# A change to a kernel

A Trainium2 kernel in Tile. Each change is traced through the code before it is run; then its result is given, and at the end why.

## The inputs

From the reference program:

~~~python
kernel_name = 'mk_seq_postln_d2_jaxref_r8_ea76f7'
~~~

The reference program's inputs, by name, type and shape:

~~~text
L0_attn_inputs: float32 [4, 512, 128]
L0_attn_ln_gamma: float32 [128]
L0_attn_ln_beta: float32 [128]
L0_attn_Wq: float32 [16, 16]
L0_attn_bq: float32 [16]
L0_attn_Wk: float32 [16, 16]
L0_attn_bk: float32 [16]
L0_attn_Wv: float32 [16, 16]
L0_attn_bv: float32 [16]
L0_attn_Wp: float32 [16, 16]
L0_attn_u_bias: float32 [8, 16]
L0_attn_v_bias: float32 [8, 16]
L0_attn_Wo: float32 [128, 128]
L0_attn_bo: float32 [128]
L0_ffn_rms_w: float32 [128]
L0_ffn_gate_w: float32 [8, 128]
L0_ffn_W1: float32 [8, 128, 512]
L0_ffn_b1: float32 [8, 512]
L0_ffn_W2: float32 [8, 512, 128]
L0_ffn_b2: float32 [8, 128]
L1_attn_W_in: float32 [128, 512]
L1_attn_b_in: float32 [512]
L1_attn_conv_w: float32 [256, 1, 3]
L1_attn_conv_b: float32 [256]
L1_attn_Wa: float32 [256, 256]
L1_attn_ba: float32 [256]
L1_attn_Wb: float32 [256, 256]
L1_attn_bb: float32 [256]
L1_attn_Wc: float32 [256, 256]
L1_attn_bc: float32 [256]
L1_attn_Wo: float32 [256, 128]
L1_attn_bo: float32 [128]
L1_attn_gamma: float32 [128]
L1_attn_beta: float32 [128]
L1_ffn_router_w: float32 [128, 14]
L1_ffn_w1: float32 [14, 128, 256]
L1_ffn_b1: float32 [14, 256]
L1_ffn_w2: float32 [14, 256, 128]
L1_ffn_b2: float32 [14, 128]
~~~

## The kernel

This version passes the check below. Parts that the changes do not touch are left out, as marked.

~~~python
import math
from contextlib import ExitStack
import numpy as np
import concourse.bass as bass
import concourse.tile as tile
from concourse import mybir
from concourse.masks import make_identity
from concourse._compat import with_exitstack
F32 = mybir.dt.float32
U32 = mybir.dt.uint32
I32 = mybir.dt.int32
AF = mybir.ActivationFunctionType
ALU = mybir.AluOpType
AX = mybir.AxisListType
P = 128
B, S, D = 4, 512, 128
H, DH = 8, 16
NT = S // P
NG = 2
E0, F0 = 8, 512
E1, F1 = 14, 256
INNER = 256
GROUPS = ((0, 1), (2, 3))
GT = len(GROUPS[0]) * NT
NOV = GT - 1
_COLS = {}
def _col_layout():
    at = 0
    for name, n in (
        ("ln_gamma", 1), ("ln_beta", 1), ("bq", 1), ("u", 1), ("v", 1), ("bk", NG), ("rms_w", 1),
        ("b_in", 4), ("conv_w", 6), ("conv_b", 2), ("ba", 2), ("bb", 2), ("bc", 2),
        ("gamma", 1), ("beta", 1), ("b1_0", E0 * F0 // P), ("b1_1", E1 * F1 // P),
        ("gate", E0), ("router", E1),
    ):
        _COLS[name] = (at, n)
        at += n
    return at
NCOLS = _col_layout()
W_BDQT, W_RHS, W_BDK, W_BDV, W_WO = 0, 1, 7, 9, 10
NW = 12
R_BO0, R_BV, R_BO1 = 0, 1, 2
T_LA, T_LB, T_RA, T_RB, T_PE = 0, 1, 2, 3, 4
@with_exitstack
def tile_kernel(ctx: ExitStack, tc: tile.TileContext, x, wpack, cols, rows, tabs, b2bd0, b2bd1,
                W1_0, W2_0, W_in, Wabc, Wo1, W1_1, W2_1, out):
    nc = tc.nc
    const = ctx.enter_context(tc.tile_pool(name="const", bufs=1))
    keep = ctx.enter_context(tc.tile_pool(name="keep", bufs=B))
    keep2 = ctx.enter_context(tc.tile_pool(name="keep2", bufs=2))
    small = ctx.enter_context(tc.tile_pool(name="small", bufs=3))
    psum = ctx.enter_context(tc.tile_pool(name="psum", bufs=2, space=bass.MemoryType.PSUM))
    attn_ctx = ExitStack()
    ap1 = attn_ctx.enter_context(tc.tile_pool(name="ap1", bufs=1))
    ap2 = attn_ctx.enter_context(tc.tile_pool(name="ap2", bufs=2))
    ap3 = attn_ctx.enter_context(tc.tile_pool(name="ap3", bufs=3))
    def ps(tag, name):
        return psum.tile([P, 512], F32, tag=tag, name=name)
    xs = [keep.tile([P, NT, D], F32, tag="xs", name=f"xs{b}") for b in range(B)]
    def load_x(b):
        nc.sync.dma_start(xs[b], x[b].rearrange("(n p) d -> p n d", p=P))
    load_x(0)
    colt = const.tile([P, NCOLS], F32, name="colt")
    nc.sync.dma_start(colt, cols)
    wp = ap1.tile([P, NW, P], F32, name="wp")
    nc.sync.dma_start(wp, wpack.rearrange("p (n d) -> p n d", d=P))
    tab = ap1.tile([P, NG, 5, S], F32, name="tab")
    for g in range(NG):
        nc.sync.dma_start(tab[:, g], tabs[g])
    rowt = const.tile([P, 3, D], F32, name="rowt")
# ... lines 70 to 72 left out
    b2t0 = const.tile([P, NT * D], F32, name="b2t0")
    nc.sync.dma_start(b2t0, b2bd0)
    w1t0 = const.tile([P, E0, F0], F32, name="w1t0")
    w2t0 = const.tile([P, E0, F0 // P, D], F32, name="w2t0")
# ... lines 77 to 79 left out
    wint = const.tile([P, 2 * INNER], F32, name="wint")
    nc.sync.dma_start(wint, W_in)
    wabct = const.tile([P, 3, 2, INNER], F32, name="wabct")
    for i, w in enumerate(Wabc):
        nc.sync.dma_start(wabct[:, i], w.rearrange("(c p) f -> p c f", p=P))
    wo1t = const.tile([P, 2, D], F32, name="wo1t")
    nc.sync.dma_start(wo1t, Wo1.rearrange("(c p) d -> p c d", p=P))
    def col(name, i=0):
        at = _COLS[name][0] + i
        return colt[:, at : at + 1]
    def colr(name):
        at, n = _COLS[name]
        return colt[:, at : at + n]
    ident = const.tile([P, P], F32, name="ident")
    make_identity(nc, ident)
    eps5 = const.tile([P, 1], F32, name="eps5")
    nc.gpsimd.memset(eps5, 1e-5)
    eps6 = const.tile([P, 1], F32, name="eps6")
    nc.gpsimd.memset(eps6, 1e-6)
    low = const.tile([P, P], F32, name="low")
    nc.gpsimd.memset(low, 1.0)
    nc.gpsimd.affine_select(out=low, in_=low, compare_op=ALU.is_ge, fill=0.0, base=0,
                            pattern=[[-1, P]], channel_multiplier=1)
    nxt = const.tile([P, P + 1], F32, name="nxt")
    nc.gpsimd.memset(nxt, 0.0)
    nc.gpsimd.affine_select(out=nxt, in_=nxt, compare_op=ALU.not_equal, fill=1.0, base=1,
                            pattern=[[-1, P + 1]], channel_multiplier=1)
    tri = const.tile([P, P], F32, name="tri")
    nc.gpsimd.memset(tri, 1.0)
    nc.gpsimd.affine_select(out=tri, in_=tri, compare_op=ALU.is_ge, fill=0.0, base=0,
                            pattern=[[1, P]], channel_multiplier=-1)
    ones = const.tile([P, P], F32, name="ones")
    nc.gpsimd.memset(ones, 1.0)
    def counting(name, pattern, base=0, channel_multiplier=0):
        shape = [P, *(n for _, n in pattern)]
        whole = const.tile(shape, I32, name=f"{name}i")
        nc.gpsimd.iota(whole, pattern=pattern, base=base, channel_multiplier=channel_multiplier)
        t = const.tile(shape, F32, name=name)
        nc.gpsimd.tensor_copy(t, whole)
        return t
    row = counting("row", [[0, 1]], channel_multiplier=1)
# ... lines 121 to 129 left out
    zero = const.tile([P, 3, D], F32, name="zero")
# ... lines 131 to 137 left out
    def rsqrt_of(src, n, eps, scale, name):
        root = small.tile([P, n], F32, tag=f"root{n}", name=f"root_{name}")
        nc.scalar.activation(root, src, AF.Sqrt, bias=eps, scale=scale)
        rstd = small.tile([P, n], F32, tag=f"rstd{n}", name=f"rstd_{name}")
        nc.vector.reciprocal(rstd, root)
        return rstd
    def normalize(dst, src, name):
        st = small.tile([P, NT, 6], F32, tag="st", name=f"st_{name}")
        mv = small.tile([P, NT, 2], F32, tag="mv", name=f"mv_{name}")
        for n in range(NT):
            nc.vector.bn_stats(st[:, n, :], src[:, n, :])
        for n in range(NT):
            nc.vector.bn_aggr(mv[:, n, :], st[:, n, :])
        rstd = rsqrt_of(mv[:, :, 1], NT, eps5, 1.0, name)
        for n in range(NT):
            nc.vector.tensor_scalar(dst[:, n, :], src[:, n, :], mv[:, n, 0:1], rstd[:, n : n + 1],
                                    ALU.subtract, ALU.mult)
    def transposed(src, tag, name):
        pt = ps(tag, name)
        for n in range(NT):
            nc.tensor.transpose(pt[:, n * P : (n + 1) * P], src[:, n, :], ident)
        return pt
    def over(ap, n_e):
        return ap.unsqueeze(2).to_broadcast([P, NT, n_e])
    chosen, shares, slots, extra = {}, {}, {}, {}
    def route(xT, weights, n_e, b2t, base, b, layer):
        nm = f"{layer}_{b}"
        gr, at = b // len(GROUPS[0]), b % len(GROUPS[0]) * NT
        if at == 0:
            chosen[layer, gr] = keep2.tile([P, GT, n_e], F32, tag=f"chosen{layer}", name=f"chosen{nm}")
        mine = chosen[layer, gr][:, at : at + NT, :]
        pl = ps("p3", f"pl{nm}")
        lg = pl[:, : NT * n_e].rearrange("p (n e) -> p n e", e=n_e)
        for n in range(NT):
            nc.tensor.matmul(lg[:, n, :], lhsT=xT[:, n * P : (n + 1) * P], rhs=weights, start=True, stop=True)
        mx = small.tile([P, NT], F32, tag="mx", name=f"mx{nm}")
        nc.vector.tensor_reduce(mx, lg, AX.X, ALU.max)
        eq = small.tile([P, NT, n_e], F32, tag=f"eq{n_e}", name=f"eq{nm}")
        nc.vector.tensor_tensor(eq, lg, over(mx, n_e), ALU.is_equal)
        ex = small.tile([P, NT, n_e], F32, tag=f"ex{n_e}", name=f"ex{nm}")
# ... lines 178 to 180 left out
        first = small.tile([P, NT], F32, tag="first", name=f"first{nm}")
        nc.vector.tensor_reduce(first, eq, AX.X, ALU.max)
        nc.vector.tensor_tensor(mine, eq, over(first, n_e), ALU.is_equal)
        sm = small.tile([P, NT], F32, tag="sm", name=f"sm{nm}")
        nc.vector.tensor_reduce(sm, ex, AX.X, ALU.add)
        share = keep.tile([P, NT], F32, tag=f"share{layer}", name=f"share{nm}")
        nc.vector.reciprocal(share, sm)
        shares[layer, b] = share
        w = small.tile([P, NT, 32], F32, tag="w", name=f"w{nm}")
        nc.gpsimd.memset(w, 0.0)
        nc.vector.tensor_tensor(w[:, :, :n_e], mine, over(share, n_e), ALU.mult)
        pw = ps("p3", f"pw{nm}")
        nc.tensor.transpose(pw[:, :P], w.rearrange("p n e -> p (n e)"), ident)
        wT = small.tile([P, P], F32, tag="wT", name=f"wT{nm}")
        nc.scalar.copy(wT, pw[:, :P])
        pb = ps("p3", f"pb{nm}")
        nc.tensor.matmul(pb, lhsT=wT, rhs=b2t, start=True, stop=True)
        return base, pb
    def add_b2(base, pb):
        flat = base.rearrange("p n d -> p (n d)")
        nc.vector.tensor_tensor(flat, pb, flat, ALU.add)
    def dispatch(gr, rows_of, n_e, n_f, b1, layer):
        nm = f"{layer}_{gr}"
        nf = n_f // P
        eq = chosen[layer, gr]
        cum = small.tile([P, GT + 1, n_e], F32, tag=f"cum{layer}", name=f"cum{nm}")
# ... lines 207 to 209 left out
        pc = ps("p3", f"cnt{nm}")
        nc.tensor.matmul(pc[:, :n_e], lhsT=ones, rhs=cum[:, GT, :], start=True, stop=True)
        pr_ = ps("p3", f"rank{nm}")
        flat = pr_[:, : GT * n_e]
        nc.tensor.matmul(flat, lhsT=tri, rhs=eq.rearrange("p n e -> p (n e)"), start=True, stop=False)
        nc.tensor.matmul(flat, lhsT=ones, rhs=cum[:, :GT, :].rearrange("p n e -> p (n e)"), start=False, stop=True)
        rank = flat.rearrange("p (n e) -> p n e", e=n_e)
        more = small.tile([P, n_e, NOV], F32, tag=f"more{layer}", name=f"more{nm}")
        nc.vector.tensor_tensor(more, pc[:, :n_e].unsqueeze(2).to_broadcast([P, n_e, NOV]), over_[n_e], ALU.is_gt)
        nb = small.tile([P, n_e], F32, tag=f"nb{layer}", name=f"nb{nm}")
        nc.vector.tensor_reduce(nb, more, AX.X, ALU.add)
        end = small.tile([P, n_e], F32, tag=f"end{layer}", name=f"end{nm}")
        nc.vector.tensor_tensor_scan(end, ones[:, :n_e], nb, 0.0, ALU.mult, ALU.add)
        begin = small.tile([P, n_e], F32, tag=f"begin{layer}", name=f"begin{nm}")
        nc.vector.tensor_tensor(begin, end, nb, ALU.subtract)
        jump = small.tile([P, n_e], F32, tag=f"jump{layer}", name=f"jump{nm}")
        nc.vector.scalar_tensor_tensor(jump, begin, float(P), slot1[n_e], ALU.mult, ALU.add)
        far = small.tile([P, GT, n_e], F32, tag=f"far{layer}", name=f"far{nm}")
# ... lines 228 to 232 left out
        slot = small.tile([P, GT], F32, tag="slot", name=f"slot{nm}")
        nc.vector.tensor_reduce(slot, far, AX.X, ALU.add)
        at = keep2.tile([P, GT], I32, tag=f"at{layer}", name=f"at{nm}")
# ... lines 236 to 246 left out
        past = small.tile([P, NOV, n_e], F32, tag=f"past{layer}", name=f"past{nm}")
        nc.vector.tensor_tensor(past, end.unsqueeze(1).to_broadcast([P, NOV, n_e]), block[n_e], ALU.is_le)
        who = small.tile([P, NOV], F32, tag="who", name=f"who{nm}")
        nc.vector.tensor_reduce(who, past, AX.X, ALU.add)
        nc.vector.tensor_scalar(who, who, float(n_e - 1), None, ALU.min)
        idx = keep2.tile([P, 1 + nf, NOV], I32, tag=f"idx{layer}", name=f"idx{nm}")
        nc.vector.tensor_scalar(idx[:, 0, :], who, float(P), row, ALU.mult, ALU.add)
        whole = small.tile([P, NOV], F32, tag="whole", name=f"whole{nm}")
# ... lines 255 to 258 left out
        pick = small.tile([P, NOV, n_e], F32, tag=f"past{layer}", name=f"pick{nm}")
        nc.vector.tensor_tensor(pick, ramps[n_e].unsqueeze(1).to_broadcast([P, NOV, n_e]),
                                who.unsqueeze(2).to_broadcast([P, NOV, n_e]), ALU.is_equal)
        b1x = keep2.tile([P, NOV, nf], F32, tag=f"b1x{layer}", name=f"b1x{nm}")
        all_b1 = colr(b1).rearrange("p (e c) -> p c e", c=nf)
        for c in range(nf):
            one_b1 = small.tile([P, NOV, n_e], F32, tag=f"oneb1_{layer}", name=f"oneb1_{nm}_{c}")
# ... lines 266 to 268 left out
    wq = ap1.tile([P, NG, 4, P], F32, name="wq")
    qb = ap1.tile([P, NG, 2], F32, name="qb")
    bqu = ap1.tile([P, 1], F32, name="bqu")
    bqv = ap1.tile([P, 1], F32, name="bqv")
    nc.vector.tensor_tensor(bqu, col("bq"), col("u"), ALU.add)
    nc.vector.tensor_tensor(bqv, col("bq"), col("v"), ALU.add)
    for g in range(NG):
        pw = ps("p0", f"pwq{g}")
        nc.tensor.matmul(pw[:, : 3 * P], lhsT=wp[:, W_BDQT, :],
                         rhs=wp[:, W_RHS + 3 * g : W_RHS + 3 * g + 3, :].rearrange("p n d -> p (n d)"),
                         start=True, stop=True)
        nc.vector.tensor_copy(wq[:, g, 0:3, :].rearrange("p n d -> p (n d)"), pw[:, : 3 * P])
        nc.vector.tensor_tensor(wq[:, g, 3, :], wq[:, g, 0, :], wq[:, g, 1, :], ALU.add)
        pb = ps("p1", f"pqb{g}")
        nc.tensor.matmul(pb[:, 0:1], lhsT=wp[:, W_RHS + 3 * g, :], rhs=bqu, start=True, stop=False)
        nc.tensor.matmul(pb[:, 0:1], lhsT=wp[:, W_RHS + 3 * g + 1, :], rhs=bqv, start=False, stop=True)
        nc.tensor.matmul(pb[:, 1:2], lhsT=wp[:, W_RHS + 3 * g + 2, :], rhs=bqv, start=True, stop=True)
        nc.vector.tensor_copy(qb[:, g, :], pb[:, 0:2])
    def attn_prep(b):
        xh = ap2.tile([P, NT, D], F32, tag="xh", name=f"xh{b}")
        normalize(xh, xs[b], f"a{b}")
        yield
        xnT = ap2.tile([P, S + 1], F32, tag="xnT", name=f"xnT{b}")
        nc.gpsimd.memset(xnT[:, S : S + 1], 0.0)
        pt = transposed(xh, "p3", f"pxn{b}")
        nc.scalar.activation(xnT[:, :S], pt, AF.Identity, bias=col("ln_beta"), scale=col("ln_gamma"))
        xb = ap2.tile([P, NT, D], F32, tag="xb", name=f"xb{b}")
        for n in range(NT):
            nc.gpsimd.tensor_tensor(xb[:, n, :], xs[b][:, n, :], rowt[:, R_BO0, :], ALU.add)
        QL = ap2.tile([P, NG, S], F32, tag="QL", name=f"QL{b}")
        QR = ap2.tile([P, NG, S], F32, tag="QR", name=f"QR{b}")
        K = ap2.tile([P, NG, S], F32, tag="K", name=f"K{b}")
        V = ap2.tile([P, NT, H, 2 * DH], F32, tag="V", name=f"V{b}")
        nc.gpsimd.memset(V, 0.0)
        yield
        for g in range(NG):
            for side, dst in ((0, QL), (1, QR)):
                nm = f"{b}_{g}_{side}"
                pa = ps("p3", f"pqa{nm}")
                if side == 0:
                    nc.tensor.matmul(pa, lhsT=wq[:, g, 3, :], rhs=xnT[:, 0:S], start=True, stop=True)
                else:
                    nc.tensor.matmul(pa, lhsT=wq[:, g, 0, :], rhs=xnT[:, 0:S], start=True, stop=False)
                    nc.tensor.matmul(pa, lhsT=wq[:, g, 1, :], rhs=xnT[:, 1 : S + 1], start=False, stop=True)
                t1 = ap2.tile([P, S], F32, tag="t1", name=f"t1{nm}")
                nc.vector.scalar_tensor_tensor(t1, pa, qb[:, g, 0:1], tab[:, g, T_LA + 2 * side, :], ALU.add, ALU.mult)
                pb = ps("p3", f"pqb{nm}")
                nc.tensor.matmul(pb, lhsT=wq[:, g, 2, :], rhs=xnT[:, side : S + side], start=True, stop=True)
                t2 = ap2.tile([P, S], F32, tag="t2", name=f"t2{nm}")
                nc.vector.scalar_tensor_tensor(t2, pb, qb[:, g, 1:2], tab[:, g, T_LB + 2 * side, :], ALU.add, ALU.mult)
                nc.gpsimd.tensor_tensor(dst[:, g, :], t1, t2, ALU.add)
                yield
            pk = ps("p3", f"pk{b}_{g}")
            nc.tensor.matmul(pk, lhsT=wp[:, W_BDK + g, :], rhs=xnT[:, 0:S], start=True, stop=True)
            nc.vector.scalar_tensor_tensor(K[:, g, :], pk, col("bk", g), tab[:, g, T_PE, :], ALU.add, ALU.add)
            yield
        pv = ps("p3", f"pv{b}")
        for n in range(NT):
            nc.tensor.matmul(pv[:, n * P : (n + 1) * P], lhsT=xnT[:, n * P : (n + 1) * P], rhs=wp[:, W_BDV, :],
                             start=True, stop=True)
        for n in range(NT):
            nc.vector.tensor_tensor(V[:, n, :, :DH], pv[:, n * P : (n + 1) * P].rearrange("p (h d) -> p h d", d=DH),
                                    rowt[:, R_BV, :].rearrange("p (h d) -> p h d", d=DH), ALU.add)
        prepared[b] = (QL, QR, K, V, xb)
    prepared = {}
    x1, xf_of, xfT = {}, {}, {}
    def scores(b, t, h):
        QL, QR, K, _, _ = prepared[b]
        g, j = h // 4, 32 * (h % 4)
        rows_ = slice(j, j + 32)
        q = slice(t * P, (t + 1) * P)
        nm = f"{b}_{t}_{h}"
        c0 = t * P
        main = ps("p0", f"main{nm}")
        aux = ps("p1", f"aux{nm}")
        wd = min(P + 1, S - c0)
        if t > 0:
            nc.tensor.matmul(main[:, :c0], lhsT=QL[rows_, g, q], rhs=K[rows_, g, :c0], start=True, stop=True)
        nc.tensor.matmul(main[:, c0:], lhsT=QR[rows_, g, q], rhs=K[rows_, g, c0:], start=True, stop=True)
        nc.tensor.matmul(aux[:, :P], lhsT=QL[rows_, g, q], rhs=K[rows_, g, c0 : c0 + P], start=True, stop=True)
        nc.tensor.matmul(aux[:, P : P + wd], lhsT=QL[j : j + DH, g, q], rhs=K[j : j + DH, g, c0 : c0 + wd],
                         start=True, stop=True)
        nc.vector.copy_predicated(main[:, c0 : c0 + P], low.bitcast(U32), aux[:, :P])
        nc.vector.copy_predicated(main[:, c0 : c0 + wd], nxt[:, :wd].bitcast(U32), aux[:, P : P + wd])
        nmax = small.tile([P, 1], F32, tag="nmax", name=f"nmax{nm}")
        nc.vector.tensor_reduce(nmax, main, AX.X, ALU.max, negate=True)
        pr = ap3.tile([P, S], F32, tag="pr", name=f"pr{nm}")
        sm = small.tile([P, 1], F32, tag="rowsum", name=f"rowsum{nm}")
        nc.scalar.activation(pr, main, AF.Exp, bias=nmax, accum_out=sm)
        rinv = small.tile([P, 1], F32, tag="rinv", name=f"rinv{nm}")
        nc.vector.reciprocal(rinv, sm)
        pn = ap3.tile([P, S], F32, tag="pn", name=f"pn{nm}")
        nc.gpsimd.tensor_scalar(pn, pr, rinv, 1.0, ALU.mult, ALU.mult)
        return pn
    def flip(b, t, h, pn):
        nm = f"{b}_{t}_{h}"
        ptr = ps("p2", f"ptr{nm}")
        for c in range(NT):
            nc.tensor.transpose(ptr[:, c * P : (c + 1) * P], pn[:, c * P : (c + 1) * P], ident)
        prT = ap3.tile([P, NT, P], F32, tag="prT", name=f"prT{nm}")
        nc.scalar.copy(prT.rearrange("p c q -> p (c q)"), ptr)
        return prT
    ctxs, xrs = {}, {}
    def values(b, t, h, prT):
        V = prepared[b][3]
        if h == 0:
            ctxs[b, t] = ps("p3", f"ctx{b}_{t}")
        g, j = h // 4, 32 * (h % 4)
        for c in range(NT):
            nc.tensor.matmul(ctxs[b, t][j : j + 32, g * P : (g + 1) * P], lhsT=V[:, c, h, :], rhs=prT[:, c, :],
                             start=(c == 0), stop=(c == NT - 1))
        if h == H - 1:
            project(b, t)
    def project(b, t):
        nm = f"{b}_{t}"
        xb = prepared[b][4]
        cT = ap2.tile([P, NG, P], F32, tag="cT", name=f"cT{nm}")
        nc.scalar.copy(cT.rearrange("p g q -> p (g q)"), ctxs[b, t][:, : NG * P])
        po = ps("p3", f"po{nm}")
        for g in range(NG):
            nc.tensor.matmul(po[:, :D], lhsT=cT[:, g, :], rhs=wp[:, W_WO + g, :], start=(g == 0), stop=(g == NG - 1))
        if t == 0:
            xrs[b] = ap2.tile([P, NT, D], F32, tag="xr", name=f"xr{b}")
        nc.vector.tensor_tensor(xrs[b][:, t, :], po[:, :D], xb[:, t, :], ALU.add)
    def attn_end(b):
        x1[b] = keep.tile([P, NT, D], F32, tag="x1", name=f"x1_{b}")
        normalize(x1[b], xrs[b], f"b{b}")
        ms = small.tile([P, NT], F32, tag="ms", name=f"ms{b}")
        sq = ap2.tile([P, D], F32, tag="sq", name=f"sq{b}")
        for n in range(NT):
            nc.scalar.activation(sq, x1[b][:, n, :], AF.Square, accum_out=ms[:, n : n + 1])
        rr = rsqrt_of(ms, NT, eps6, 1.0 / D, f"r{b}")
        xf = keep2.tile([P, NT, D], F32, tag="xf", name=f"xf{b}")
        xf_of[b] = xf
        for n in range(NT):
            nc.vector.tensor_scalar(xf[:, n, :], x1[b][:, n, :], rr[:, n : n + 1], None, ALU.mult)
        yield
        pt = transposed(xf, "p3", f"pxf{b}")
        xfT[b] = keep2.tile([P, S], F32, tag="xfT", name=f"xfT{b}")
        nc.scalar.activation(xfT[b], pt, AF.Identity, scale=col("rms_w"))
        yield
        after = route(xfT[b], colr("gate"), E0, b2t0, x1[b], b, 0)
        yield
        if b == GROUPS[b // len(GROUPS[0])][-1]:
            dispatch(b // len(GROUPS[0]), xf_of, E0, F0, "b1_0", 0)
        add_b2(*after)
    def drain(gen):
        for _ in gen:
            pass
    drain(attn_prep(0))
    steps = [(b, t, h) for b in range(B) for t in range(NT) for h in range(H)]
    side = []
    probs, flipped = {}, {}
    for k in range(len(steps) + 3):
        if k < len(steps):
            b, t, h = steps[k]
            if t == 1 and h == 0:
                if b > 0:
                    side.append(attn_end(b - 1))
                if b + 1 < B:
                    side.append(attn_prep(b + 1))
            probs[k] = scores(b, t, h)
        if 0 <= k - 2 < len(steps):
            flipped[k - 2] = flip(*steps[k - 2], probs.pop(k - 2))
        if k >= 3:
            values(*steps[k - 3], flipped.pop(k - 3))
        if side and next(side[0], "end") == "end":
            side.pop(0)
    for gen in side:
        drain(gen)
    drain(attn_end(B - 1))
    attn_ctx.close()
    mid = ctx.enter_context(tc.tile_pool(name="mid", bufs=2))
    one = ctx.enter_context(tc.tile_pool(name="one", bufs=1))
    dyn = ctx.enter_context(tc.tile_pool(name="dyn", bufs=3))
    late = ctx.enter_context(tc.tile_pool(name="late", bufs=B))
    b2t1 = one.tile([P, NT * D], F32, name="b2t1")
    nc.sync.dma_start(b2t1, b2bd1)
    w1t1 = one.tile([P, E1, F1], F32, name="w1t1")
    w2t1 = one.tile([P, E1, F1 // P, D], F32, name="w2t1")
# ... lines 449 to 451 left out
    x2, x3, x3T, res = {}, {}, {}, {}
    def experts(gr, layer, w1t, w2t, W1, W2, n_e, n_f, b1, func, scale):
        nf = n_f // P
        nblocks = n_e + NOV
        nm = f"{layer}_{gr}"
# ... lines 457 to 459 left out
        def take(i):
            wd = dyn.tile([P, 2 * n_f], F32, tag="wd", name=f"wd{nm}_{i}")
            parts = [(wd[:, :n_f], W1r, 0, n_e * P)]
            parts += [(wd[:, n_f + c * D : n_f + (c + 1) * D], W2r, 1 + c, n_e * n_f) for c in range(nf)]
            for to, of, k, n in parts:
                nc.gpsimd.indirect_dma_start(
                    out=to, out_offset=None, in_=of,
                    in_offset=bass.IndirectOffsetOnAxis(ap=idx[:, k, i : i + 1], axis=0),
                    bounds_check=n - 1, oob_is_err=False)
            extras[i] = wd
        def w1_of(j, fc):
            at = slice(fc * P, (fc + 1) * P)
            return w1t[:, j, at] if j < n_e else extras[j - n_e][:, at]
        def w2_of(j, fc):
            return w2t[:, j, fc, :] if j < n_e else extras[j - n_e][:, n_f + fc * D : n_f + (fc + 1) * D]
        sets = [range(k, min(k + 4, nblocks)) for k in range(0, nblocks, 4)]
        xts, ys, hs = {}, {}, {}
        def fetch(s):
            js = sets[s]
            rows_ = mid.tile([P, 4, D], F32, tag="rows", name=f"rows{nm}_{s}")
            nc.sync.dma_start(rows_[:, : len(js), :],
                              sent[layer, gr][js[0] * P : (js[-1] + 1) * P].rearrange("(n p) d -> p n d", p=P))
            pt = ps("p3", f"pxs{nm}_{s}")
            for n in range(len(js)):
                nc.tensor.transpose(pt[:, n * P : (n + 1) * P], rows_[:, n, :], ident)
            xt = mid.tile([P, 4 * P], F32, tag="xt", name=f"xt{nm}_{s}")
            if scale is None:
# ... lines 487 to 490 left out
        def up(j):
            xt = xts[j // 4]
            ph = ps(("p0", "p1")[j % 2], f"ph{nm}_{j}")
            for fc in range(nf):
                nc.tensor.matmul(ph[:, fc * P : (fc + 1) * P], lhsT=w1_of(j, fc),
                                 rhs=xt[:, j % 4 * P : (j % 4 + 1) * P], start=True, stop=True)
            hb = mid.tile([P, nf, P], F32, tag="hb", name=f"hb{nm}_{j}")
            bias = colr(b1)[:, j * nf : (j + 1) * nf] if j < n_e else b1x[:, j - n_e, :]
            nc.vector.tensor_tensor(hb, ph[:, : nf * P].rearrange("p (c t) -> p c t", t=P),
                                    bias.unsqueeze(2).to_broadcast([P, nf, P]), ALU.add)
            nc.scalar.activation(hb, hb, func)
            hs[j] = hb
        def down(j):
            hT = hs.pop(j)
            py = ps("p2", f"py{nm}_{j}")
            for fc in range(nf):
                nc.tensor.matmul(py[:, :D], lhsT=hT[:, fc, :], rhs=w2_of(j, fc), start=(fc == 0), stop=(fc == nf - 1))
            if j % 4 == 0:
                ys[j // 4] = mid.tile([P, 4, D], F32, tag="ys", name=f"ys{nm}_{j}")
            y = ys[j // 4]
            nc.vector.tensor_copy(y[:, j % 4, :], py[:, :D])
            js = sets[j // 4]
            if j == js[-1]:
                nc.sync.dma_start(made[layer, gr][js[0] * P : (j + 1) * P].rearrange("(n p) d -> p n d", p=P),
                                  y[:, : len(js), :])
# ... lines 516 to 527 left out
    def collect(b, layer, base):
        gr, at = b // len(GROUPS[0]), b % len(GROUPS[0]) * NT
        back = mid.tile([P, NT, D], F32, tag="back", name=f"back{layer}_{b}")
        for n in range(NT):
            nc.gpsimd.indirect_dma_start(
                out=back[:, n, :], out_offset=None, in_=made[layer, gr][:, :],
                in_offset=bass.IndirectOffsetOnAxis(ap=slots[layer, gr][:, at + n : at + n + 1], axis=0),
                bounds_check=n_slots[layer] * P - 1, oob_is_err=False)
        for n in range(NT):
            nc.vector.scalar_tensor_tensor(base[:, n, :], back[:, n, :], shares[layer, b][:, n : n + 1],
                                           base[:, n, :], ALU.mult, ALU.add)
    def recurrence(b):
        xh = mid.tile([P, NT, D], F32, tag="gxh", name=f"gxh{b}")
        normalize(xh, x2[b], f"g{b}")
        xb = mid.tile([P, NT, D], F32, tag="gxb", name=f"gxb{b}")
        nc.vector.scalar_tensor_tensor(xb, x2[b], 2.0, rowt[:, R_BO1, :].unsqueeze(1).to_broadcast([P, NT, D]),
                                       ALU.mult, ALU.add)
        yield
        pt = transposed(xh, "p3", f"pgx{b}")
        xnT = mid.tile([P, S], F32, tag="gxnT", name=f"gxnT{b}")
        nc.vector.tensor_scalar(xnT, pt, col("gamma"), col("beta"), ALU.mult, ALU.add)
        yield
        pp = one.tile([P, 2, S + 2], F32, tag="pp", name=f"pp{b}")
        cv = one.tile([P, 2, S], F32, tag="cv", name=f"cv{b}")
        sg = one.tile([P, 2, S], F32, tag="sg", name=f"sg{b}")
        u = one.tile([P, 2, S], F32, tag="u", name=f"u{b}")
        for i in range(2):
            nc.gpsimd.memset(pp[:, i, 0:2], 0.0)
            pj = ps("p3", f"pj{b}_{i}")
            nc.tensor.matmul(pj, lhsT=wint[:, i * P : (i + 1) * P], rhs=xnT, start=True, stop=True)
            nc.vector.tensor_scalar(pp[:, i, 2:], pj, col("b_in", i), None, ALU.add)
            nc.vector.tensor_scalar(cv[:, i, :], pp[:, i, 2:], col("conv_w", 3 * i + 2), col("conv_b", i),
                                    ALU.mult, ALU.add)
            for k in (1, 0):
                nc.vector.scalar_tensor_tensor(cv[:, i, :], pp[:, i, k : k + S], col("conv_w", 3 * i + k),
                                               cv[:, i, :], ALU.mult, ALU.add)
        yield
        for i in range(2):
            pj = ps("p3", f"pg{b}_{i}")
            nc.tensor.matmul(pj, lhsT=wint[:, (2 + i) * P : (3 + i) * P], rhs=xnT, start=True, stop=True)
            nc.scalar.activation(sg[:, i, :], pj, AF.Sigmoid, bias=col("b_in", 2 + i))
            nc.scalar.activation(u[:, i, :], cv[:, i, :], AF.Sigmoid)
            nc.vector.tensor_tensor(u[:, i, :], u[:, i, :], cv[:, i, :], ALU.mult)
# ... lines 571 to 573 left out
        for k, (name, func) in enumerate((("ba", AF.Sigmoid), ("bb", AF.Sigmoid), ("bc", AF.Tanh))):
            gt = one.tile([P, 2, S], F32, tag=f"gt{k}", name=f"gt{k}_{b}")
            for i in range(2):
                pa = ps("p3", f"pa{k}_{b}_{i}")
                for kc in range(2):
                    nc.tensor.matmul(pa, lhsT=wabct[:, k, kc, i * P : (i + 1) * P], rhs=u[:, kc, :],
                                     start=(kc == 0), stop=(kc == 1))
                nc.scalar.activation(gt[:, i, :], pa, func, bias=col(name, i))
            gates.append(gt)
        ga, gb, gc = gates
        for i in range(2):
            nc.vector.tensor_tensor(gb[:, i, :], gb[:, i, :], u[:, i, :], ALU.mult)
            nc.vector.tensor_tensor_scan(cv[:, i, :], ga[:, i, :], gb[:, i, :], 0.0, ALU.mult, ALU.add)
            nc.vector.tensor_tensor(gc[:, i, :], gc[:, i, :], cv[:, i, :], ALU.mult)
            nc.vector.tensor_tensor(gc[:, i, :], gc[:, i, :], u[:, i, :], ALU.add)
        yield
        po = ps("p3", f"pgo{b}")
        for n in range(NT):
            for kc in range(2):
                nc.tensor.matmul(po[:, n * P : (n + 1) * P], lhsT=gc[:, kc, n * P : (n + 1) * P], rhs=wo1t[:, kc, :],
                                 start=(kc == 0), stop=(kc == 1))
        flat = xb.rearrange("p n d -> p (n d)")
        nc.vector.tensor_tensor(flat, po, flat, ALU.add)
        x3[b] = keep.tile([P, NT, D], F32, tag="x1", name=f"x3_{b}")
        normalize(x3[b], xb, f"h{b}")
        yield
        pt = transposed(x3[b], "p3", f"px3{b}")
        x3T[b] = keep2.tile([P, S], F32, tag="xfT", name=f"x3T{b}")
        nc.vector.tensor_copy(x3T[b], pt)
        yield
        after = route(x3T[b], colr("router"), E1, b2t1, res[b], b, 1)
# ... lines 605 to 608 left out
    def layer0_end(b):
        collect(b, 0, x1[b])
        x2[b] = keep.tile([P, NT, D], F32, tag="xs", name=f"x2_{b}")
        normalize(x2[b], x1[b], f"c{b}")
    def layer1_end(b):
        collect(b, 1, res[b])
        normalize(res[b], res[b], f"d{b}")
        nc.sync.dma_start(out[b].rearrange("(n p) d -> p n d", p=P), res[b])
    for gr in range(len(GROUPS)):
        experts(gr, 0, w1t0, w2t0, W1_0, W2_0, E0, F0, "b1_0", AF.Silu, col("rms_w"))
    for gr, batches in enumerate(GROUPS):
        for b in batches:
            layer0_end(b)
        for b in batches:
            res[b] = late.tile([P, NT, D], F32, tag="res", name=f"res{b}")
# ... lines 624 to 652 left out
def _lay_out(i):
# ... lines 654 to 658 left out
    def put(name, a):
        at, n = _COLS[name]
        cols[:, at : at + n] = np.asarray(a).reshape(n, P).T
# ... lines 662 to 676 left out
    put("bq", np.tile(i["L0_attn_bq"], H))
# ... lines 678 to 690 left out
    rows = np.stack([i["L0_attn_bo"], np.tile(i["L0_attn_bv"], H), i["L1_attn_bo"]]).reshape(1, 3 * D)
    def by_tile(b2):
        o = np.zeros((NT, 32, NT, D), f4)
        for n in range(NT):
            o[n, : b2.shape[0], n] = b2
        return o.reshape(P, NT * D)
# ... lines 697 to 704 left out
def kernel(**inputs):
# ... lines 706 to 710 left out
    for name, v in _lay_out(inputs).items():
        v = np.ascontiguousarray(v)
        arrays[f"in_{name}_dram"] = v
        a[name] = nc.dram_tensor(f"in_{name}_dram", v.shape, mybir.dt.from_np(v.dtype), kind="ExternalInput").ap()
    o = nc.dram_tensor("out_0_dram", (B, S, D), F32, kind="ExternalOutput").ap()
# ... lines 716 to 722 left out
~~~

## The check

Each version is built for the chip and then run in the instruction-level simulator with its race detector on. The run must end, and the outputs must be finite and agree with the reference within bounds. A version can fail by a data race, a semaphore race, a deadlock, NaN or inf, wrong values, a read of memory that it has not written, or a refusal by the build. The simulator fills memory that was never written with NaN and refuses most reads of bytes that still belong to an earlier tile. Tile gives a tile its slot at its first write; tiles of one tag take their slots in the order in which the code first writes them, while other ready work may be reordered; a deadlock over slots is found when the kernel is built.

## Change 1, to the kernel above

~~~diff
--- before.py
+++ after.py
@@ -50,11 +50,12 @@
     small = ctx.enter_context(tc.tile_pool(name="small", bufs=3))
     psum = ctx.enter_context(tc.tile_pool(name="psum", bufs=2, space=bass.MemoryType.PSUM))
     attn_ctx = ExitStack()
+    psum_a = attn_ctx.enter_context(tc.tile_pool(name="psum_a", bufs=1, space=bass.MemoryType.PSUM))
     ap1 = attn_ctx.enter_context(tc.tile_pool(name="ap1", bufs=1))
     ap2 = attn_ctx.enter_context(tc.tile_pool(name="ap2", bufs=2))
-    ap3 = attn_ctx.enter_context(tc.tile_pool(name="ap3", bufs=3))
-    def ps(tag, name):
-        return psum.tile([P, 512], F32, tag=tag, name=name)
+    ap6 = attn_ctx.enter_context(tc.tile_pool(name="ap6", bufs=6))
+    def ps(name):
+        return psum.tile([P, 512], F32, tag="any", name=name)
     xs = [keep.tile([P, NT, D], F32, tag="xs", name=f"xs{b}") for b in range(B)]
     def load_x(b):
         nc.sync.dma_start(xs[b], x[b].rearrange("(n p) d -> p n d", p=P))
@@ -100,10 +101,10 @@
     nc.gpsimd.memset(low, 1.0)
     nc.gpsimd.affine_select(out=low, in_=low, compare_op=ALU.is_ge, fill=0.0, base=0,
                             pattern=[[-1, P]], channel_multiplier=1)
-    nxt = const.tile([P, P + 1], F32, name="nxt")
-    nc.gpsimd.memset(nxt, 0.0)
-    nc.gpsimd.affine_select(out=nxt, in_=nxt, compare_op=ALU.not_equal, fill=1.0, base=1,
-                            pattern=[[-1, P + 1]], channel_multiplier=1)
+    spread = const.tile([P, P], F32, name="spread")
+    nc.gpsimd.memset(spread, 0.0)
+    nc.gpsimd.affine_select(out=spread, in_=spread, compare_op=ALU.not_equal, fill=1.0, base=-DH,
+                            pattern=[[-2 * DH, 4], [0, 2 * DH]], channel_multiplier=1)
     tri = const.tile([P, P], F32, name="tri")
     nc.gpsimd.memset(tri, 1.0)
     nc.gpsimd.affine_select(out=tri, in_=tri, compare_op=ALU.is_ge, fill=0.0, base=0,
@@ -152,8 +153,8 @@
         for n in range(NT):
             nc.vector.tensor_scalar(dst[:, n, :], src[:, n, :], mv[:, n, 0:1], rstd[:, n : n + 1],
                                     ALU.subtract, ALU.mult)
-    def transposed(src, tag, name):
-        pt = ps(tag, name)
+    def transposed(src, name):
+        pt = ps(name)
         for n in range(NT):
             nc.tensor.transpose(pt[:, n * P : (n + 1) * P], src[:, n, :], ident)
         return pt
@@ -166,7 +167,7 @@
         if at == 0:
             chosen[layer, gr] = keep2.tile([P, GT, n_e], F32, tag=f"chosen{layer}", name=f"chosen{nm}")
         mine = chosen[layer, gr][:, at : at + NT, :]
-        pl = ps("p3", f"pl{nm}")
+        pl = ps(f"pl{nm}")
         lg = pl[:, : NT * n_e].rearrange("p (n e) -> p n e", e=n_e)
         for n in range(NT):
             nc.tensor.matmul(lg[:, n, :], lhsT=xT[:, n * P : (n + 1) * P], rhs=weights, start=True, stop=True)
@@ -189,11 +190,11 @@
         w = small.tile([P, NT, 32], F32, tag="w", name=f"w{nm}")
         nc.gpsimd.memset(w, 0.0)
         nc.vector.tensor_tensor(w[:, :, :n_e], mine, over(share, n_e), ALU.mult)
-        pw = ps("p3", f"pw{nm}")
+        pw = ps(f"pw{nm}")
         nc.tensor.transpose(pw[:, :P], w.rearrange("p n e -> p (n e)"), ident)
         wT = small.tile([P, P], F32, tag="wT", name=f"wT{nm}")
         nc.scalar.copy(wT, pw[:, :P])
-        pb = ps("p3", f"pb{nm}")
+        pb = ps(f"pb{nm}")
         nc.tensor.matmul(pb, lhsT=wT, rhs=b2t, start=True, stop=True)
         return base, pb
     def add_b2(base, pb):
@@ -207,9 +208,9 @@
         nc.vector.memset(cum[:, 0, :], 0.0)
         for n in range(GT):
             nc.vector.tensor_tensor(cum[:, n + 1, :], cum[:, n, :], eq[:, n, :], ALU.add)
-        pc = ps("p3", f"cnt{nm}")
+        pc = ps(f"cnt{nm}")
         nc.tensor.matmul(pc[:, :n_e], lhsT=ones, rhs=cum[:, GT, :], start=True, stop=True)
-        pr_ = ps("p3", f"rank{nm}")
+        pr_ = ps(f"rank{nm}")
         flat = pr_[:, : GT * n_e]
         nc.tensor.matmul(flat, lhsT=tri, rhs=eq.rearrange("p n e -> p (n e)"), start=True, stop=False)
         nc.tensor.matmul(flat, lhsT=ones, rhs=cum[:, :GT, :].rearrange("p n e -> p (n e)"), start=False, stop=True)
@@ -273,13 +274,13 @@
     nc.vector.tensor_tensor(bqu, col("bq"), col("u"), ALU.add)
     nc.vector.tensor_tensor(bqv, col("bq"), col("v"), ALU.add)
     for g in range(NG):
-        pw = ps("p0", f"pwq{g}")
+        pw = ps(f"pwq{g}")
         nc.tensor.matmul(pw[:, : 3 * P], lhsT=wp[:, W_BDQT, :],
                          rhs=wp[:, W_RHS + 3 * g : W_RHS + 3 * g + 3, :].rearrange("p n d -> p (n d)"),
                          start=True, stop=True)
         nc.vector.tensor_copy(wq[:, g, 0:3, :].rearrange("p n d -> p (n d)"), pw[:, : 3 * P])
         nc.vector.tensor_tensor(wq[:, g, 3, :], wq[:, g, 0, :], wq[:, g, 1, :], ALU.add)
-        pb = ps("p1", f"pqb{g}")
+        pb = ps(f"pqb{g}")
         nc.tensor.matmul(pb[:, 0:1], lhsT=wp[:, W_RHS + 3 * g, :], rhs=bqu, start=True, stop=False)
         nc.tensor.matmul(pb[:, 0:1], lhsT=wp[:, W_RHS + 3 * g + 1, :], rhs=bqv, start=False, stop=True)
         nc.tensor.matmul(pb[:, 1:2], lhsT=wp[:, W_RHS + 3 * g + 2, :], rhs=bqv, start=True, stop=True)
@@ -290,7 +291,7 @@
         yield
         xnT = ap2.tile([P, S + 1], F32, tag="xnT", name=f"xnT{b}")
         nc.gpsimd.memset(xnT[:, S : S + 1], 0.0)
-        pt = transposed(xh, "p3", f"pxn{b}")
+        pt = transposed(xh, f"pxn{b}")
         nc.scalar.activation(xnT[:, :S], pt, AF.Identity, bias=col("ln_beta"), scale=col("ln_gamma"))
         xb = ap2.tile([P, NT, D], F32, tag="xb", name=f"xb{b}")
         for n in range(NT):
@@ -299,30 +300,30 @@
         QR = ap2.tile([P, NG, S], F32, tag="QR", name=f"QR{b}")
         K = ap2.tile([P, NG, S], F32, tag="K", name=f"K{b}")
         V = ap2.tile([P, NT, H, 2 * DH], F32, tag="V", name=f"V{b}")
-        nc.gpsimd.memset(V, 0.0)
+        nc.gpsimd.memset(V[:, :, :, DH:], 0.0)
+        nc.gpsimd.memset(V[:, :, :, DH : DH + 1], 1.0)
         yield
         for g in range(NG):
             for side, dst in ((0, QL), (1, QR)):
                 nm = f"{b}_{g}_{side}"
-                pa = ps("p3", f"pqa{nm}")
+                pa = ps(f"pqa{nm}")
                 if side == 0:
                     nc.tensor.matmul(pa, lhsT=wq[:, g, 3, :], rhs=xnT[:, 0:S], start=True, stop=True)
                 else:
                     nc.tensor.matmul(pa, lhsT=wq[:, g, 0, :], rhs=xnT[:, 0:S], start=True, stop=False)
                     nc.tensor.matmul(pa, lhsT=wq[:, g, 1, :], rhs=xnT[:, 1 : S + 1], start=False, stop=True)
-                t1 = ap2.tile([P, S], F32, tag="t1", name=f"t1{nm}")
-                nc.vector.scalar_tensor_tensor(t1, pa, qb[:, g, 0:1], tab[:, g, T_LA + 2 * side, :], ALU.add, ALU.mult)
-                pb = ps("p3", f"pqb{nm}")
+                nc.vector.scalar_tensor_tensor(dst[:, g, :], pa, qb[:, g, 0:1], tab[:, g, T_LA + 2 * side, :], ALU.add, ALU.mult)
+                pb = ps(f"pqb{nm}")
                 nc.tensor.matmul(pb, lhsT=wq[:, g, 2, :], rhs=xnT[:, side : S + side], start=True, stop=True)
                 t2 = ap2.tile([P, S], F32, tag="t2", name=f"t2{nm}")
                 nc.vector.scalar_tensor_tensor(t2, pb, qb[:, g, 1:2], tab[:, g, T_LB + 2 * side, :], ALU.add, ALU.mult)
-                nc.gpsimd.tensor_tensor(dst[:, g, :], t1, t2, ALU.add)
+                nc.gpsimd.tensor_tensor(dst[:, g, :], dst[:, g, :], t2, ALU.add)
                 yield
-            pk = ps("p3", f"pk{b}_{g}")
+            pk = ps(f"pk{b}_{g}")
             nc.tensor.matmul(pk, lhsT=wp[:, W_BDK + g, :], rhs=xnT[:, 0:S], start=True, stop=True)
             nc.vector.scalar_tensor_tensor(K[:, g, :], pk, col("bk", g), tab[:, g, T_PE, :], ALU.add, ALU.add)
             yield
-        pv = ps("p3", f"pv{b}")
+        pv = ps(f"pv{b}")
         for n in range(NT):
             nc.tensor.matmul(pv[:, n * P : (n + 1) * P], lhsT=xnT[:, n * P : (n + 1) * P], rhs=wp[:, W_BDV, :],
                              start=True, stop=True)
@@ -332,61 +333,74 @@
         prepared[b] = (QL, QR, K, V, xb)
     prepared = {}
     x1, xf_of, xfT = {}, {}, {}
-    def scores(b, t, h):
+    def scores(b, t, p, between):
         QL, QR, K, _, _ = prepared[b]
-        g, j = h // 4, 32 * (h % 4)
-        rows_ = slice(j, j + 32)
+        nm = f"{b}_{t}_{p}"
         q = slice(t * P, (t + 1) * P)
+        c0 = t * P
+        wd = min(P, S - c0 - 1)
+        main = psum_a.tile([P, 2, S], F32, tag="main", bufs=2, name=f"main{nm}")
+        aux = psum_a.tile([P, 2, 4, P], F32, tag="aux", name=f"aux{nm}")
+        def score(i, out, Q, k0, k1, n=2 * DH):
+            h = 2 * p + i
+            r = slice(32 * (h % 4), 32 * (h % 4) + n)
+            nc.tensor.matmul(out, lhsT=Q[r, h // 4, q], rhs=K[r, h // 4, k0:k1], start=True, stop=True)
+        def diagonal(i):
+            score(i, aux[:, i, 0, :], QL, c0, c0 + P)
+            score(i, aux[:, i, 1, :wd], QL, c0 + 1, c0 + 1 + wd, DH)
+        diagonal(0)
+        score(1, main[:, 1, c0:], QR, c0, S)
+        if t > 0:
+            score(0, main[:, 0, :c0], QL, 0, c0)
+            score(1, main[:, 1, :c0], QL, 0, c0)
+        between()
+        score(0, main[:, 0, c0:], QR, c0, S)
+        diagonal(1)
+        nc.vector.copy_predicated(main[:, :, c0 : c0 + P], low.bitcast(U32).unsqueeze(1).to_broadcast([P, 2, P]),
+                                  aux[:, :, 0, :])
+        nc.vector.copy_predicated(main[:, :, c0 + 1 : c0 + 1 + wd],
+                                  ident[:, :wd].bitcast(U32).unsqueeze(1).to_broadcast([P, 2, wd]), aux[:, :, 1, :wd])
+        nmax = small.tile([P, 2], F32, tag="nmax", name=f"nmax{nm}")
+        nc.vector.tensor_reduce(nmax, main, AX.X, ALU.max, negate=True)
+        prs = []
+        for i in range(2):
+            pr = ap6.tile([P, S], F32, tag="pr", name=f"pr{nm}_{i}")
+            nc.scalar.activation(pr, main[:, i, :], AF.Exp, bias=nmax[:, i : i + 1])
+            prs.append(pr)
+        return prs
+    def flip(b, t, h, pr):
         nm = f"{b}_{t}_{h}"
-        c0 = t * P
-        main = ps("p0", f"main{nm}")
-        aux = ps("p1", f"aux{nm}")
-        wd = min(P + 1, S - c0)
-        if t > 0:
-            nc.tensor.matmul(main[:, :c0], lhsT=QL[rows_, g, q], rhs=K[rows_, g, :c0], start=True, stop=True)
-        nc.tensor.matmul(main[:, c0:], lhsT=QR[rows_, g, q], rhs=K[rows_, g, c0:], start=True, stop=True)
-        nc.tensor.matmul(aux[:, :P], lhsT=QL[rows_, g, q], rhs=K[rows_, g, c0 : c0 + P], start=True, stop=True)
-        nc.tensor.matmul(aux[:, P : P + wd], lhsT=QL[j : j + DH, g, q], rhs=K[j : j + DH, g, c0 : c0 + wd],
-                         start=True, stop=True)
-        nc.vector.copy_predicated(main[:, c0 : c0 + P], low.bitcast(U32), aux[:, :P])
-        nc.vector.copy_predicated(main[:, c0 : c0 + wd], nxt[:, :wd].bitcast(U32), aux[:, P : P + wd])
-        nmax = small.tile([P, 1], F32, tag="nmax", name=f"nmax{nm}")
-        nc.vector.tensor_reduce(nmax, main, AX.X, ALU.max, negate=True)
-        pr = ap3.tile([P, S], F32, tag="pr", name=f"pr{nm}")
-        sm = small.tile([P, 1], F32, tag="rowsum", name=f"rowsum{nm}")
-        nc.scalar.activation(pr, main, AF.Exp, bias=nmax, accum_out=sm)
-        rinv = small.tile([P, 1], F32, tag="rinv", name=f"rinv{nm}")
-        nc.vector.reciprocal(rinv, sm)
-        pn = ap3.tile([P, S], F32, tag="pn", name=f"pn{nm}")
-        nc.gpsimd.tensor_scalar(pn, pr, rinv, 1.0, ALU.mult, ALU.mult)
-        return pn
-    def flip(b, t, h, pn):
-        nm = f"{b}_{t}_{h}"
-        ptr = ps("p2", f"ptr{nm}")
+        ptr = ps(f"ptr{nm}")
         for c in range(NT):
-            nc.tensor.transpose(ptr[:, c * P : (c + 1) * P], pn[:, c * P : (c + 1) * P], ident)
-        prT = ap3.tile([P, NT, P], F32, tag="prT", name=f"prT{nm}")
+            nc.tensor.transpose(ptr[:, c * P : (c + 1) * P], pr[:, c * P : (c + 1) * P], ident)
+        prT = ap6.tile([P, NT, P], F32, tag="prT", name=f"prT{nm}")
         nc.scalar.copy(prT.rearrange("p c q -> p (c q)"), ptr)
         return prT
-    ctxs, xrs = {}, {}
-    def values(b, t, h, prT):
+    cTs, xrs = {}, {}
+    def values(b, t, g, prTs):
         V = prepared[b][3]
-        if h == 0:
-            ctxs[b, t] = ps("p3", f"ctx{b}_{t}")
-        g, j = h // 4, 32 * (h % 4)
+        nm = f"{b}_{t}_{g}"
+        pc = ps(f"ctx{nm}")
         for c in range(NT):
-            nc.tensor.matmul(ctxs[b, t][j : j + 32, g * P : (g + 1) * P], lhsT=V[:, c, h, :], rhs=prT[:, c, :],
-                             start=(c == 0), stop=(c == NT - 1))
-        if h == H - 1:
-            project(b, t)
+            for i in range(4):
+                nc.tensor.matmul(pc[32 * i : 32 * i + 32, :P], lhsT=V[:, c, 4 * g + i, :], rhs=prTs[i][:, c, :],
+                                 start=(c == 0), stop=(c == NT - 1))
+        if g == 0:
+            cTs[b, t] = ap2.tile([P, NG, P], F32, tag="cT", name=f"cT{b}_{t}")
+        nc.vector.tensor_copy(cTs[b, t][:, g, :], pc[:, :P])
     def project(b, t):
         nm = f"{b}_{t}"
         xb = prepared[b][4]
-        cT = ap2.tile([P, NG, P], F32, tag="cT", name=f"cT{nm}")
-        nc.scalar.copy(cT.rearrange("p g q -> p (g q)"), ctxs[b, t][:, : NG * P])
-        po = ps("p3", f"po{nm}")
+        cT = cTs.pop((b, t)).rearrange("p g q -> p (g q)")
+        pn = ps(f"pn{nm}")
+        nc.tensor.matmul(pn[:, : NG * P], lhsT=spread, rhs=cT, start=True, stop=True)
+        cN = ap2.tile([P, NG * P], F32, tag="cN", name=f"cN{nm}")
+        nc.vector.reciprocal(cN, pn[:, : NG * P])
+        nc.vector.tensor_tensor(cN, cN, cT, ALU.mult)
+        po = ps(f"po{nm}")
         for g in range(NG):
-            nc.tensor.matmul(po[:, :D], lhsT=cT[:, g, :], rhs=wp[:, W_WO + g, :], start=(g == 0), stop=(g == NG - 1))
+            nc.tensor.matmul(po[:, :D], lhsT=cN[:, g * P : (g + 1) * P], rhs=wp[:, W_WO + g, :],
+                             start=(g == 0), stop=(g == NG - 1))
         if t == 0:
             xrs[b] = ap2.tile([P, NT, D], F32, tag="xr", name=f"xr{b}")
         nc.vector.tensor_tensor(xrs[b][:, t, :], po[:, :D], xb[:, t, :], ALU.add)
@@ -403,7 +417,7 @@
         for n in range(NT):
             nc.vector.tensor_scalar(xf[:, n, :], x1[b][:, n, :], rr[:, n : n + 1], None, ALU.mult)
         yield
-        pt = transposed(xf, "p3", f"pxf{b}")
+        pt = transposed(xf, f"pxf{b}")
         xfT[b] = keep2.tile([P, S], F32, tag="xfT", name=f"xfT{b}")
         nc.scalar.activation(xfT[b], pt, AF.Identity, scale=col("rms_w"))
         yield
@@ -416,29 +430,41 @@
         for _ in gen:
             pass
     drain(attn_prep(0))
-    steps = [(b, t, h) for b in range(B) for t in range(NT) for h in range(H)]
+    steps = [(b, t, p) for b in range(B) for t in range(NT) for p in range(H // 2)]
     side = []
     probs, flipped = {}, {}
-    for k in range(len(steps) + 3):
+    for k in range(len(steps) + 2):
+        def turn(i):
+            if k >= 2:
+                b, t, p = steps[k - 2]
+                flipped[2 * p + i] = flip(b, t, 2 * p + i, probs[k - 2][i])
+        turn(0)
         if k < len(steps):
-            b, t, h = steps[k]
-            if t == 1 and h == 0:
+            b, t, p = steps[k]
+            if t == 1 and p == 0:
                 if b > 0:
                     side.append(attn_end(b - 1))
                 if b + 1 < B:
                     side.append(attn_prep(b + 1))
-            probs[k] = scores(b, t, h)
-        if 0 <= k - 2 < len(steps):
-            flipped[k - 2] = flip(*steps[k - 2], probs.pop(k - 2))
-        if k >= 3:
-            values(*steps[k - 3], flipped.pop(k - 3))
-        if side and next(side[0], "end") == "end":
-            side.pop(0)
+            probs[k] = scores(b, t, p, lambda: turn(1))
+        else:
+            turn(1)
+        if k >= 2:
+            del probs[k - 2]
+            b, t, p = steps[k - 2]
+            if p % 2 == 1:
+                values(b, t, p // 2, [flipped.pop(4 * (p // 2) + i) for i in range(4)])
+            if p == H // 2 - 1:
+                project(b, t)
+        for _ in range(2):
+            if side and next(side[0], "end") == "end":
+                side.pop(0)
     for gen in side:
         drain(gen)
     drain(attn_end(B - 1))
     attn_ctx.close()
     mid = ctx.enter_context(tc.tile_pool(name="mid", bufs=2))
+    psum_e = ctx.enter_context(tc.tile_pool(name="psum_e", bufs=3, space=bass.MemoryType.PSUM))
     one = ctx.enter_context(tc.tile_pool(name="one", bufs=1))
     dyn = ctx.enter_context(tc.tile_pool(name="dyn", bufs=3))
     late = ctx.enter_context(tc.tile_pool(name="late", bufs=B))
@@ -479,7 +505,7 @@
             rows_ = mid.tile([P, 4, D], F32, tag="rows", name=f"rows{nm}_{s}")
             nc.sync.dma_start(rows_[:, : len(js), :],
                               sent[layer, gr][js[0] * P : (js[-1] + 1) * P].rearrange("(n p) d -> p n d", p=P))
-            pt = ps("p3", f"pxs{nm}_{s}")
+            pt = ps(f"pxs{nm}_{s}")
             for n in range(len(js)):
                 nc.tensor.transpose(pt[:, n * P : (n + 1) * P], rows_[:, n, :], ident)
             xt = mid.tile([P, 4 * P], F32, tag="xt", name=f"xt{nm}_{s}")
@@ -490,7 +516,7 @@
             xts[s] = xt
         def up(j):
             xt = xts[j // 4]
-            ph = ps(("p0", "p1")[j % 2], f"ph{nm}_{j}")
+            ph = psum_e.tile([P, 512], F32, tag="ph", name=f"ph{nm}_{j}")
             for fc in range(nf):
                 nc.tensor.matmul(ph[:, fc * P : (fc + 1) * P], lhsT=w1_of(j, fc),
                                  rhs=xt[:, j % 4 * P : (j % 4 + 1) * P], start=True, stop=True)
@@ -502,7 +528,7 @@
             hs[j] = hb
         def down(j):
             hT = hs.pop(j)
-            py = ps("p2", f"py{nm}_{j}")
+            py = psum_e.tile([P, 512], F32, tag="py", name=f"py{nm}_{j}")
             for fc in range(nf):
                 nc.tensor.matmul(py[:, :D], lhsT=hT[:, fc, :], rhs=w2_of(j, fc), start=(fc == 0), stop=(fc == nf - 1))
             if j % 4 == 0:
@@ -543,7 +569,7 @@
         nc.vector.scalar_tensor_tensor(xb, x2[b], 2.0, rowt[:, R_BO1, :].unsqueeze(1).to_broadcast([P, NT, D]),
                                        ALU.mult, ALU.add)
         yield
-        pt = transposed(xh, "p3", f"pgx{b}")
+        pt = transposed(xh, f"pgx{b}")
         xnT = mid.tile([P, S], F32, tag="gxnT", name=f"gxnT{b}")
         nc.vector.tensor_scalar(xnT, pt, col("gamma"), col("beta"), ALU.mult, ALU.add)
         yield
@@ -553,7 +579,7 @@
         u = one.tile([P, 2, S], F32, tag="u", name=f"u{b}")
         for i in range(2):
             nc.gpsimd.memset(pp[:, i, 0:2], 0.0)
-            pj = ps("p3", f"pj{b}_{i}")
+            pj = ps(f"pj{b}_{i}")
             nc.tensor.matmul(pj, lhsT=wint[:, i * P : (i + 1) * P], rhs=xnT, start=True, stop=True)
             nc.vector.tensor_scalar(pp[:, i, 2:], pj, col("b_in", i), None, ALU.add)
             nc.vector.tensor_scalar(cv[:, i, :], pp[:, i, 2:], col("conv_w", 3 * i + 2), col("conv_b", i),
@@ -563,7 +589,7 @@
                                                cv[:, i, :], ALU.mult, ALU.add)
         yield
         for i in range(2):
-            pj = ps("p3", f"pg{b}_{i}")
+            pj = ps(f"pg{b}_{i}")
             nc.tensor.matmul(pj, lhsT=wint[:, (2 + i) * P : (3 + i) * P], rhs=xnT, start=True, stop=True)
             nc.scalar.activation(sg[:, i, :], pj, AF.Sigmoid, bias=col("b_in", 2 + i))
             nc.scalar.activation(u[:, i, :], cv[:, i, :], AF.Sigmoid)
@@ -574,7 +600,7 @@
         for k, (name, func) in enumerate((("ba", AF.Sigmoid), ("bb", AF.Sigmoid), ("bc", AF.Tanh))):
             gt = one.tile([P, 2, S], F32, tag=f"gt{k}", name=f"gt{k}_{b}")
             for i in range(2):
-                pa = ps("p3", f"pa{k}_{b}_{i}")
+                pa = ps(f"pa{k}_{b}_{i}")
                 for kc in range(2):
                     nc.tensor.matmul(pa, lhsT=wabct[:, k, kc, i * P : (i + 1) * P], rhs=u[:, kc, :],
                                      start=(kc == 0), stop=(kc == 1))
@@ -587,7 +613,7 @@
             nc.vector.tensor_tensor(gc[:, i, :], gc[:, i, :], cv[:, i, :], ALU.mult)
             nc.vector.tensor_tensor(gc[:, i, :], gc[:, i, :], u[:, i, :], ALU.add)
         yield
-        po = ps("p3", f"pgo{b}")
+        po = ps(f"pgo{b}")
         for n in range(NT):
             for kc in range(2):
                 nc.tensor.matmul(po[:, n * P : (n + 1) * P], lhsT=gc[:, kc, n * P : (n + 1) * P], rhs=wo1t[:, kc, :],
@@ -597,7 +623,7 @@
         x3[b] = keep.tile([P, NT, D], F32, tag="x1", name=f"x3_{b}")
         normalize(x3[b], xb, f"h{b}")
         yield
-        pt = transposed(x3[b], "p3", f"px3{b}")
+        pt = transposed(x3[b], f"px3{b}")
         x3T[b] = keep2.tile([P, S], F32, tag="xfT", name=f"x3T{b}")
         nc.vector.tensor_copy(x3T[b], pt)
         yield
~~~

### Trace

**Step 1. Inventory, in diff order.**
- Pools: `psum_a` (PSUM, bufs=1) is added inside `attn_ctx`. `ap3` becomes `ap6` with bufs=6. `ps` now always uses tag `any`.
- Constants: `nxt` [P,129] goes and `spread` [P,128] comes.
- `transposed`, `route`, `dispatch`, the `wq`/`qb` set-up, `recurrence` and `fetch`: only the tag changes.
- `attn_prep`: `V` gets two partial memsets. `t1` goes, and `dst[:, g, :]` is summed in place.
- `scores` works on a head pair, with `main` [P,2,S] and `aux` [P,2,4,P]. Row sums and the division leave it.
- `flip` transposes unnormalised `pr`. `values` handles one group of four heads. `project` divides.
- The main loop has pair steps, a `turn` closure and two side calls per trip.
- `psum_e` (bufs=3) holds tags `ph` and `py`.

**Step 2. PSUM space.** Tag `any` takes 2 banks. `main` is 2·512·4 = 4096 bytes, two banks, with bufs=2: 4 banks. `aux` is 2·4·128·4 = 4096 bytes, one buffer: 2 banks. The total is 8 of 8. After `attn_ctx.close()`, `psum_e` takes 3+3 = 6, plus 2 for `any`: 8 again. Both fit exactly.

**Step 3. SBUF in the attention phase, in bytes per partition, rounded to 32.**
- `keep`: 16384 + 256 = 16640.
- `keep2`: about 5312·2 = 10624.
- `const`: `colt` 448, `rowt` 1536, `b2t0` 2048, two of 16384, `wint` 2048, `wabct` 6144, `wo1t` 1024, five [P,P] 2560, `zero` 1536; with the counting tables about 53184.
- `small`: about 5984·3 = 17952.
- `ap1`: 6144 + 20480 + 4096 + 96 = 30816.
- `ap2`: `xh`, `xb`, `t2`, `xr` 2048 each, `xnT` 2080, `QL`/`QR`/`K`/`V` 4096 each, `cT` and `cN` 1024 each, `sq` 512: 29216·2 = 58432.
- `ap6`: 2·2048·6 = 24576.

The sum is 212224. The Trainium skill's SBUF page gives about 208 KiB usable, 212992. Growth over the passing version is +6144 (`ap6`), −4096 (`t1`), +2048 (`cN`), minus about 224, so +3872. It fits by a few hundred bytes, but several table and dispatch lines are left out and are estimates here. This is a narrow margin, and no overflow is shown.

**Step 4. `spread`.** The expression is −16 + p − 32a + 0·b over [4,32]. It is zero at p = 32a+16, so `spread[32a+16, 32a+b] = 1`. The element count 4·32 = 128 matches the tile. The printed code has no other two-dimensional pattern on a flat tile, so acceptance by the builder stays a small risk.

**Step 5. Does `V` hold unwritten bytes?** Columns 16..31 are set to 0, then column 16 to 1, both on GpSimd over the same partitions and ordered by tracked overlap. Columns 0..15 come from `nc.vector.tensor_tensor(V[:, n, :, :DH], ...)`. All 32 are covered. Row 32i+16 of `pc` is therefore the sum of `pr` over keys, which is exactly what `spread` picks.

**Step 6. Division.** `pn[m,q] = cT[32(m//32)+16, q]`, width 256. Each sum is at least 1, because the row maximum contributes exp(0). `cN` becomes value/sum in rows 0..15, 1 in row 16 and 0 in rows 17..31. Row 16 now meets row 32i+16 of `wp[:, W_WO + g, :]`, which formerly met a zero. Whether that padding is zero is set in `_lay_out`, left out, so no fault can be charged to it. `reciprocal` has one PSUM input; the multiply reads SBUF only.

**Step 7. Scores, ranges.** At t=0: c0=0, wd=128; `main[:, i, 0:]` is 512 columns, one bank. At t=1: `:128` from QL and `128:` from QR. At t=3: c0=384, wd=min(128,127)=127, keys 385..511. Old `nxt` selected column p+1. The new code writes `main[..., c0+1+p]` from `aux[..., 1, p]` through `ident`, the same element. At t=3, partition 127 has no column in the 127-wide mask, as required. Both heads get both parts for t>0. No unwritten aux column is read: reads are `[...,0,:]` and `[...,1,:wd]`.

**Step 8. Row tiles in one bank?** Heads 2p and 2p+1 start at different 32-row strips. The PSUM page warns that different row tiles writing one bank × quadrant collide. Here head i writes only bank i of `main` and of `aux`; its 32-row and 16-row products begin at the same strip. The next pair changes strips in the same `aux` bank, but the `copy_predicated` reads and the slot release stand between. No collision arises.

**Step 9. Written bits.** Every score matmul is a complete group, so clearing the bank harms nothing. In `values`, four groups interleave: c outer, i inner, start at c=0. Outputs are `pc[32 * i : 32 * i + 32, :P]`, one quadrant each. The PSUM page states that such groups are independent, so the second group's clear leaves the first's bits alone.

**Step 10. Vector operands.** `copy_predicated` takes data from PSUM `aux` and its mask from SBUF: one PSUM tensor input. The mask broadcasts to [P,2,128] or [P,2,wd], matching the output. `tensor_reduce` over [P,2,512] gives `nmax` [P,2]. The Exp bias is a [P,1] column of it.

**Step 11. In-place `dst`.** DVE writes `dst[:, g, :]`, then GpSimd reads it with `t2` and writes the same elements. All is SBUF, and each step is a tracked dependency.

**Step 12. Loop indices.** k=0,1: `turn` does nothing. k=2 flips heads 0 and 1 of step 0. k=3 flips 2 and 3, then p=1 gives `values(...,0,...)` popping keys 0..3. k=5 gives g=1, then `project`. A middle trip repeats this. Steps number 64; the last trips k=64,65 take the `else` branch, flip steps 62 and 63 and end with `project(3,3)`. `cTs` is filled for g=0 and g=1 before its pop.

**Step 13. Is `prepared[b+1]` ready?** From (b,1,0), 12 trips make 24 calls. `attn_end` needs 4 and `attn_prep` 9: 13 in all. `attn_end(b-1)` starts after `project(b-1,3)`, done at trip (b,0,1). Ready in time.

**Step 14. Slots.** Can two `any` slots lock? For b=1, `pb` is alive across `dispatch`, where `pc` and `pr_` also want slots. `add_b2` depends on `pb` and `x1[b]`, not on dispatch, so it is ready work that may run and free the slot. `more` frees `pc` without `pr_`. For `prT`, 4 are live before `values`, and 2 more fit in 6. The next two wait on `values`, whose `pc` precedes their `ptr` in tag order. `pr` needs at most 6. No cycle forms.

**Step 15. Weighing.** The pool handover to `psum_e` is ordered by Tile. No certain fault was found. Leftover risks are the tight SBUF total, the Wo padding and the pattern shape. The riskiest new access is the interleaved accumulation in `values`, closed by `pc[32 * i : 32 * i + 32, :P]`. The forecast is a pass.

Verdict before the run: it passes the check (chance of passing: 77 in 100).

### Result

The version passed the check. It also gave the right result on a Trainium2 chip.

## Why change 1 passed

A near version failed with a data race:

~~~text
PsumBankConflict: PSUM bank conflict (core 0): PE WRITE(aux0_0_0_333) and the earlier PE WRITE(aux0_0_0_333) both use PSUM bank 6, partitions 0-31, and nothing orders them: the earlier instruction is PE instruction #25 and engine PE is only synchronized with PE instructions through #24. PSUM collision: two Tensor Engine matmuls from different row tiles (stationary operands at SBUF partitions 0 and 32, tiling mode 32x128) write the same PSUM bank quadrant (partitions 0-127 and 0-127) without ordering. The PE array runs different row tiles of one tiling mode concurrently; on trn2 this is NRT error 1004 (PSUM_COLLISION) at 4 or more fp32 columns per matmul and silently wrong sums at 1-2 columns [cut]
~~~

From that version to this one:

~~~diff
--- before.py
+++ after.py
@@ -341,5 +341,5 @@
         wd = min(P, S - c0 - 1)
         main = psum_a.tile([P, 2, S], F32, tag="main", bufs=2, name=f"main{nm}")
-        aux = psum_a.tile([P, 2, 2, P], F32, tag="aux", name=f"aux{nm}")
+        aux = psum_a.tile([P, 2, 4, P], F32, tag="aux", name=f"aux{nm}")
         def score(i, out, Q, k0, k1, n=2 * DH):
             h = 2 * p + i
@@ -371,5 +371,5 @@
     def flip(b, t, h, pr):
         nm = f"{b}_{t}_{h}"
-        ptr = psum_a.tile([P, S], F32, tag="ptr", name=f"ptr{nm}")
+        ptr = ps(f"ptr{nm}")
         for c in range(NT):
             nc.tensor.transpose(ptr[:, c * P : (c + 1) * P], pr[:, c * P : (c + 1) * P], ident)
~~~

The easiest place to break is `aux`, because one tile now serves two heads. Heads `2 * p` and `2 * p + 1` take their operands from adjacent 32-partition strips, so for p=0 they start at partitions 0 and 32, two different row tiles. The rule, from the PSUM skill page and repeated in the message, is that different row tiles may not write one bank × quadrant at the same time. Each score product fills all 128 output partitions and nothing orders the two heads' products, so only separate banks keep the two heads apart.

With `[P, 2, 4, P]` a head's share is 4·128·4 = 2048 bytes, one whole bank. `aux[:, 0]` and `aux[:, 1]` therefore never share one, although only two of the four blocks are used. The near version's `[P, 2, 2, P]` held both heads in 2048 bytes. The message shows two unordered PE writes to `aux0_0_0_333` in bank 6, with stationary operands at partitions 0 and 32. The message does not name the lines, but only `diagonal` writes `aux`, with head 0 at partition 0 and head 1 at partition 32, so they are one product from each `diagonal` call.

`main` already gives each head a 2048-byte bank. The second `aux` bank is paid for by moving `ptr` into tag `any`: 2 + 4 + 2 = 8 banks. In the earlier kernel each head had its own `ps("p1", ...)` tile.

The trace in hindsight. The forecast was right, and step 8 decided it: "head i writes only bank i of `main` and of `aux`", which the near version lacked for `aux`. Step 2 supplied the 4096-byte size and the total of 8 banks. Step 15 ranked the accumulation in `values` as riskiest, while the near run failed at `aux`. The result settles the SBUF fit left open in step 3, the pattern shape in step 4, the zero padding of Wo in step 6 as far as the outputs show, and the slot order in step 14. Steps 3 and 6 leaned on left-out lines.

To carry over. When two heads or other small-K matmuls from different 32-partition strips are merged into one PSUM tile, compute each one's byte range and check that no two row tiles write the same bank and quadrant unordered.
